# Softmax-weight transpose moved from TensorE to VectorE block transposes plus SBUF-to-SBUF DMAs, with PSUM pools and pipeline lags re-arranged

A Trainium2 kernel in Tile, reviewed for correctness before it was run.

## The reference

~~~python
import numpy as np
import jax
import jax.numpy as jnp
def _softmax(x, axis=-1):
    return jax.nn.softmax(x, axis=axis)
def _gelu(x):
    return jax.nn.gelu(x, approximate=True)
def _silu(x):
    return jax.nn.silu(x)
def _sigmoid(x):
    return jax.nn.sigmoid(x)
def _layernorm(x, axis=-1, eps=1e-05):
    m = jnp.mean(x, axis=axis, keepdims=True)
    v = jnp.var(x, axis=axis, keepdims=True)
    return (x - m) / jnp.sqrt(v + eps)
def _scatter_add(tgt, idx, src, axis=0):
    return tgt.at[idx].add(src)
def _segment_sum(src, seg, n):
    return jax.ops.segment_sum(src, seg, n)
kernel_name = 'mk_prb_d1_jaxref_r8_0d6f52'
def setup_inputs(seed: int=0):
    np.random.seed(seed)
    _w = jnp.asarray
    def _L0_attn_setup():
        import jax, jax.numpy as jnp
        import numpy as np
        DIM_IN, DIM_K, DIM_V, N_QUERY = (128, 128, 128, 8)
        def _kaiming_uniform(key, shape):
            fan_in = shape[-2] if len(shape) > 1 else shape[-1]
            gain = 1.0 / np.sqrt(3.0)
            bound = gain * np.sqrt(3.0 / fan_in)
            return jax.random.uniform(key, shape, jnp.float32, -bound, bound)
        key = jax.random.key(seed)
        kx, kq, kk, kv, ko = jax.random.split(key, 5)
        x = jax.random.normal(kx, (4, 256, DIM_IN), dtype=jnp.float32)
        proj_q = _kaiming_uniform(kq, (N_QUERY, DIM_IN, DIM_K))
        proj_k = _kaiming_uniform(kk, (DIM_IN, DIM_K))
        proj_v = _kaiming_uniform(kv, (DIM_IN, DIM_V))
        proj_o = _kaiming_uniform(ko, (N_QUERY, DIM_IN, DIM_V))
        return {'x': x, 'proj_q': proj_q, 'proj_k': proj_k, 'proj_v': proj_v, 'proj_o': proj_o}
    _L0_attn_in = _L0_attn_setup()
    def _L0_ffn_setup():
        import jax, jax.numpy as jnp
        import numpy as np
        A, M, H = (4, 128, 128)
        E, N = (8, 512)
        key = jax.random.key(seed)
        kx, k1, k2 = jax.random.split(key, 3)
        x = jax.random.normal(kx, (A, M, H), dtype=jnp.float32)
        w1 = jax.random.normal(k1, (E, H, N), dtype=jnp.float32) * 0.02
        w2 = jax.random.normal(k2, (E, N, H), dtype=jnp.float32) * 0.02
        return {'x': x, 'w1': w1, 'w2': w2}
    _L0_ffn_in = _L0_ffn_setup()
    _d = {'L0_attn_x': _L0_attn_in['x'], 'L0_attn_proj_q': _L0_attn_in['proj_q'], 'L0_attn_proj_k': _L0_attn_in['proj_k'], 'L0_attn_proj_v': _L0_attn_in['proj_v'], 'L0_attn_proj_o': _L0_attn_in['proj_o'], 'L0_ffn_w1': _L0_ffn_in['w1'], 'L0_ffn_w2': _L0_ffn_in['w2']}
    _x0 = _d['L0_attn_x']
    _d['L0_attn_x'] = jax.random.normal(jax.random.fold_in(jax.random.key(seed), 1), (8, 1024, 128), dtype=_x0.dtype)
    del _x0
    return _d
def reference(L0_attn_x, L0_attn_proj_q, L0_attn_proj_k, L0_attn_proj_v, L0_attn_proj_o, L0_ffn_w1, L0_ffn_w2):
    def _L0_attn_ref(x, proj_q, proj_k, proj_v, proj_o):
        import jax, jax.numpy as jnp
        import numpy as np
        DIM_IN, DIM_K, DIM_V, N_QUERY = (128, 128, 128, 8)
        def _kaiming_uniform(key, shape):
            fan_in = shape[-2] if len(shape) > 1 else shape[-1]
            gain = 1.0 / np.sqrt(3.0)
            bound = gain * np.sqrt(3.0 / fan_in)
            return jax.random.uniform(key, shape, jnp.float32, -bound, bound)
        Q = jnp.einsum('bnd,hdk->bhnk', x, proj_q)
        K = jnp.einsum('bmd,dk->bmk', x, proj_k)
        V = jnp.einsum('bmd,dv->bmv', x, proj_v)
        logits = jnp.einsum('bhnk,bmk->bhnm', Q, K)
        weights = jax.nn.softmax(logits, axis=-1)
        O = jnp.einsum('bhnm,bmv->bhnv', weights, V)
        Y = jnp.einsum('bhnv,hdv->bnd', O, proj_o)
        return Y
    def _L0_ffn_ref(x, w1, w2):
        import jax, jax.numpy as jnp
        import numpy as np
        A, M, H = (4, 128, 128)
        E, N = (8, 512)
        mid = jnp.einsum('amh,ehn->aemn', x, w1)
        out = jnp.einsum('aemn,enh->amh', mid, w2)
        return out
    x = L0_attn_x
    xn = _layernorm(x, axis=-1)
    x = x + _L0_attn_ref(xn, L0_attn_proj_q, L0_attn_proj_k, L0_attn_proj_v, L0_attn_proj_o) + _L0_ffn_ref(xn, L0_ffn_w1, L0_ffn_w2)
    return x
_drawn_inputs = setup_inputs
def setup_inputs(seed=0):
    import zlib
    import numpy as np
    out = dict(_drawn_inputs(seed))
    spreads = {}
    factors = {}
    for name, (base, spread) in spreads.items():
        noise = np.random.default_rng([zlib.crc32(name.encode()), seed]).standard_normal(out[name].shape)
        drawn = base * np.exp(spread * noise) if base else spread * noise
        out[name] = jnp.asarray(drawn.astype(out[name].dtype))
    for name, factor in factors.items():
        out[name] = (out[name] * factor).astype(out[name].dtype)
    return out
~~~

## The kernel before

This version passed the check below.

~~~python
from collections import deque
from contextlib import ExitStack
import concourse.bass as bass
import concourse.tile as tile
from concourse import mybir
from concourse.bass import ts
from concourse.masks import make_identity
from concourse._compat import with_exitstack
F32 = mybir.dt.float32
AF = mybir.ActivationFunctionType
ALU = mybir.AluOpType
AX = mybir.AxisListType
PSUM = bass.MemoryType.PSUM
@with_exitstack
def kernel_body(
    ctx: ExitStack,
    tc: tile.TileContext,
    x: bass.AP,
    proj_q: bass.AP,
    proj_k: bass.AP,
    proj_v: bass.AP,
    proj_o: bass.AP,
    w1: bass.AP,
    w2: bass.AP,
    out: bass.AP,
):
    nc = tc.nc
    P = 128
    EPS = 1e-5
    B, S, D = x.shape
    H = proj_q.shape[0]
    NE, _, NF = w1.shape
    NB = S // P
    GN = 4
    GS = GN * P
    NG = NB // GN
    NFC = NF // P
    assert D == P and S % GS == 0 and NF == GS
    const = ctx.enter_context(tc.tile_pool(name="const", bufs=1))
    batch = ctx.enter_context(tc.tile_pool(name="batch", bufs=2))
    work = ctx.enter_context(tc.tile_pool(name="work", bufs=2))
    small = ctx.enter_context(tc.tile_pool(name="small", bufs=4))
    ps_sc = ctx.enter_context(tc.tile_pool(name="ps_sc", bufs=2, space=PSUM))
    ps_tr = ctx.enter_context(tc.tile_pool(name="ps_tr", bufs=2, space=PSUM))
    ps_o = ctx.enter_context(tc.tile_pool(name="ps_o", bufs=1, space=PSUM))
    ps_m = ctx.enter_context(tc.tile_pool(name="ps_m", bufs=1, space=PSUM))
    xs, xns, xnTs, kTs, vs, accs, qTs = {}, {}, {}, {}, {}, {}, {}
    def load_x(b):
        xs[b] = batch.tile([P, NB, D], F32, tag="x", name=f"x_{b}")
        nc.sync.dma_start(xs[b], x[b].rearrange("(c p) d -> p c d", p=P))
    load_x(0)
    wk = const.tile([P, P], F32, tag="wk", name="wk")
    wv = const.tile([P, P], F32, tag="wv", name="wv")
    wq = const.tile([P, H, P], F32, tag="wq", name="wq")
    wo = const.tile([P, H, P], F32, tag="wo", name="wo")
    w1s = const.tile([P, NE, NF], F32, tag="w1s", name="w1s")
    w2s = const.tile([P, NE, NFC, D], F32, tag="w2s", name="w2s")
    nc.sync.dma_start(wk, proj_k)
    nc.sync.dma_start(wq, proj_q.rearrange("h d k -> d h k"))
    nc.sync.dma_start(wv, proj_v)
    nc.sync.dma_start(wo, proj_o.rearrange("h d v -> d h v"))
    nc.sync.dma_start(w1s, w1.rearrange("e h n -> h e n"))
    nc.sync.dma_start(w2s, w2.rearrange("e (c p) h -> p e c h", p=P))
    ident = const.tile([P, P], F32, tag="ident", name="ident")
    make_identity(nc, ident)
    eps = const.tile([P, 1], F32, tag="eps", name="eps")
    nc.gpsimd.memset(eps, EPS)
    woT = const.tile([P, H, P], F32, tag="woT", name="woT")
    w1T = const.tile([P, NE, NFC, P], F32, tag="w1T", name="w1T")
    wf = const.tile([P, P], F32, tag="wf", name="wf")
    def misc(name):
        return ps_m.tile([P, GN, P], F32, tag="misc", name=name)
    def flat(t):
        return t.rearrange("p c x -> p (c x)")
    def out_weights(g):
        def run():
            pt = misc(f"pwo_{g}")
            for c in range(GN):
                nc.tensor.transpose(pt[:, c, :], wo[:, g * GN + c, :], ident)
            nc.scalar.copy(woT[:, ts(g, GN), :], pt)
        return run
    def ffn_weights_t(e):
        def run():
            pt = misc(f"pw1_{e}")
            for c in range(NFC):
                nc.tensor.transpose(pt[:, c, :], w1s[:, e, ts(c, P)], ident)
            nc.scalar.copy(w1T[:, e], pt)
        return run
    def ffn_weights():
        pw = misc("pwf")
        for i in range(NE * NFC):
            e, c = divmod(i, NFC)
            nc.tensor.matmul(
                pw[:, 0, :],
                lhsT=w1T[:, e, c, :],
                rhs=w2s[:, e, c, :],
                start=(i == 0),
                stop=(i == NE * NFC - 1),
            )
        nc.vector.tensor_copy(wf, pw[:, 0, :])
    def ffn(b, g):
        def run():
            pf = misc(f"pf_{b}_{g}")
            for c in range(GN):
                nc.tensor.matmul(
                    pf[:, c, :],
                    lhsT=xnTs[b][:, ts(g * GN + c, P)],
                    rhs=wf,
                    start=True,
                    stop=True,
                )
            a = accs[b][:, ts(g, GN), :]
            nc.vector.tensor_add(a, pf, a)
        return run
    def layernorm(b):
        def run():
            st = small.tile([P, NB, 6], F32, tag="st", name=f"st_{b}")
            mv = small.tile([P, NB, 2], F32, tag="mv", name=f"mv_{b}")
            sd = small.tile([P, NB], F32, tag="sd", name=f"sd_{b}")
            rstd = small.tile([P, NB], F32, tag="rstd", name=f"rstd_{b}")
            for c in range(NB):
                nc.vector.bn_stats(st[:, c, :], xs[b][:, c, :])
                nc.vector.bn_aggr(mv[:, c, :], st[:, c, :])
            nc.scalar.activation(sd, mv[:, :, 1], AF.Sqrt, bias=eps)
            nc.vector.reciprocal(rstd, sd)
            xns[b] = batch.tile([P, NB, D], F32, tag="xn", name=f"xn_{b}")
            for c in range(NB):
                nc.gpsimd.tensor_scalar(
                    xns[b][:, c, :],
                    xs[b][:, c, :],
                    mv[:, c, 0:1],
                    rstd[:, c : c + 1],
                    ALU.subtract,
                    ALU.mult,
                )
            xnTs[b] = batch.tile([P, S], F32, tag="xnT", name=f"xnT_{b}")
            kTs[b] = batch.tile([P, S], F32, tag="kT", name=f"kT_{b}")
            vs[b] = batch.tile([P, NB, P], F32, tag="v", name=f"v_{b}")
            accs[b] = batch.tile([P, NB, D], F32, tag="acc", name=f"acc_{b}")
        return run
    def xn_t(b, g):
        def run():
            pt = misc(f"pxn_{b}_{g}")
            for c in range(GN):
                nc.tensor.transpose(pt[:, c, :], xns[b][:, g * GN + c, :], ident)
            nc.scalar.copy(xnTs[b][:, ts(g, GS)], flat(pt))
        return run
    def keys(b, g):
        def run():
            pk = misc(f"pk_{b}_{g}")
            nc.tensor.matmul(
                flat(pk), lhsT=wk, rhs=xnTs[b][:, ts(g, GS)], start=True, stop=True
            )
            nc.vector.tensor_copy(kTs[b][:, ts(g, GS)], flat(pk))
        return run
    def values(b, g):
        def run():
            pv = misc(f"pv_{b}_{g}")
            for c in range(GN):
                nc.tensor.matmul(
                    pv[:, c, :],
                    lhsT=xnTs[b][:, ts(g * GN + c, P)],
                    rhs=wv,
                    start=True,
                    stop=True,
                )
            nc.scalar.copy(vs[b][:, ts(g, GN), :], pv)
        return run
    def queries(b, h, g):
        def run():
            if g == 0:
                qTs[b, h] = work.tile([P, S], F32, tag="qT", name=f"qT_{b}_{h}")
            pq = misc(f"pq_{b}_{h}_{g}")
            nc.tensor.matmul(
                flat(pq), lhsT=wq[:, h, :], rhs=xnTs[b][:, ts(g, GS)], start=True, stop=True
            )
            nc.vector.tensor_copy(qTs[b, h][:, ts(g, GS)], flat(pq))
        return run
    def prepare(b):
        return (
            [layernorm(b)]
            + [xn_t(b, g) for g in range(NG)]
            + [keys(b, g) for g in range(NG)]
            + [values(b, g) for g in range(NG)]
        )
    steps = [(b, h, n) for b in range(B) for h in range(H) for n in range(NB)]
    groups = [(b, h, g) for b in range(B) for h in range(H) for g in range(NG)]
    es, sums, eTs, oTs, pos = {}, {}, {}, {}, {}
    def logits(i):
        b, h, n = steps[i]
        k, j = divmod(i, GN)
        if j == 0:
            sums[k] = small.tile([P, GN], F32, tag="sums", name=f"sums_{k}")
        pl = ps_sc.tile([P, S], F32, tag="sc", name=f"pl_{i}")
        for g in range(NG):
            nc.tensor.matmul(
                pl[:, ts(g, GS)],
                lhsT=qTs[b, h][:, ts(n, P)],
                rhs=kTs[b][:, ts(g, GS)],
                start=True,
                stop=True,
            )
        nmax = small.tile([P, 1], F32, tag="nmax", name=f"nmax_{i}")
        nc.vector.reduce_max(nmax, pl, AX.X, negate=True)
        es[i] = work.tile([P, S], F32, tag="e", name=f"e_{i}", bufs=3)
        nc.scalar.activation(
            es[i], pl, AF.Exp, bias=nmax, accum_out=sums[k][:, j : j + 1]
        )
    def weights_t(i):
        k, j = divmod(i, GN)
        if j == 0:
            eTs[k] = work.tile([P, NB, GS], F32, tag="eT", name=f"eT_{k}")
        e = es.pop(i)
        for g in range(NG):
            pt = ps_tr.tile([P, GN, P], F32, tag="tr", name=f"pt_{i}_{g}")
            for c in range(GN):
                nc.tensor.transpose(pt[:, c, :], e[:, ts(g * GN + c, P)], ident)
            dst = eTs[k][:, ts(g, GN), ts(j, P)]
            if g % 2 == 0:
                nc.vector.tensor_copy(dst, pt)
            else:
                nc.scalar.copy(dst, pt)
    def weighted_values(k, part):
        b, h, g = groups[k]
        if part == 0:
            pos[k] = ps_o.tile([P, GS], F32, tag="o", name=f"po_{k}")
        per = NB // GN
        for m in range(part * per, (part + 1) * per):
            nc.tensor.matmul(
                pos[k],
                lhsT=vs[b][:, m, :],
                rhs=eTs[k][:, m, :],
                start=(m == 0),
                stop=(m == NB - 1),
            )
        if part == GN - 1:
            oTs[k] = work.tile([P, GS], F32, tag="oT", name=f"oT_{k}")
            nc.vector.tensor_copy(oTs[k], pos.pop(k))
            del eTs[k]
    def project_out(k):
        b, h, g = groups[k]
        oT = oTs.pop(k)
        py = misc(f"py_{k}")
        for c in range(GN):
            nc.tensor.matmul(
                py[:, c, :], lhsT=oT[:, ts(c, P)], rhs=woT[:, h, :], start=True, stop=True
            )
        rinv = small.tile([P, GN], F32, tag="rinv", name=f"rinv_{k}")
        nc.vector.reciprocal(rinv, sums.pop(k))
        for c in range(GN):
            a = accs[b][:, g * GN + c, :]
            nc.vector.scalar_tensor_tensor(
                a,
                py[:, c, :],
                rinv[:, c : c + 1],
                xs[b][:, g * GN + c, :] if h == 0 else a,
                ALU.mult,
                ALU.add,
            )
        if h == H - 1:
            nc.sync.dma_start(
                out[b].rearrange("(c p) d -> p c d", p=P)[:, ts(g, GN), :],
                accs[b][:, ts(g, GN), :],
            )
    for task in prepare(0) + [queries(0, 0, g) for g in range(NG)]:
        task()
    tasks = deque([out_weights(g) for g in range(H // GN)])
    tasks.extend(ffn_weights_t(e) for e in range(NE))
    tasks.append(ffn_weights)
    for i in range(len(steps) + GN + 2):
        if i < len(steps):
            b, h, n = steps[i]
            if n == 0 and h == H // 4 and b + 1 < B:
                load_x(b + 1)
            if n == 0 and h == H // 2 and b + 1 < B:
                tasks.extend(prepare(b + 1))
            if n == 6 and h == 1:
                tasks.extend(ffn(b, g) for g in range(NG))
            if n == 0 and i + NB < len(steps):
                b2, h2, _ = steps[i + NB]
                tasks.extendleft(queries(b2, h2, g) for g in reversed(range(NG)))
            logits(i)
        k, r = divmod(i - (2 * GN + 1), GN)
        if r == 0 and k >= 0:
            project_out(k)
        elif tasks:
            tasks.popleft()()
        if 0 <= i - 1 < len(steps):
            weights_t(i - 1)
        k, part = divmod(i - (GN + 1), GN)
        if 0 <= k < len(groups):
            weighted_values(k, part)
    assert not tasks and not es and not eTs and not oTs
_INS = [
    "L0_attn_x",
    "L0_attn_proj_q",
    "L0_attn_proj_k",
    "L0_attn_proj_v",
    "L0_attn_proj_o",
    "L0_ffn_w1",
    "L0_ffn_w2",
]
_OUTS = [((8, 1024, 128), "float32")]
def kernel(**inputs):
    import numpy as _np
    import concourse.bacc as _bacc
    import concourse.tile as _tile
    from concourse import mybir as _mybir
    from concourse.bass_utils import run_bass_kernel_spmd as _run
    nc = _bacc.Bacc("TRN2", target_bir_lowering=False, num_devices=1)
    arrays, args = {}, []
    for name in _INS:
        a = _np.ascontiguousarray(inputs[name])
        arrays[f"in_{name}_dram"] = a
        args.append(nc.dram_tensor(f"in_{name}_dram", a.shape, _mybir.dt.from_np(a.dtype), kind="ExternalInput").ap())
    for i, (shape, dtype) in enumerate(_OUTS):
        dt = _mybir.dt.from_np(_np.dtype(dtype))
        args.append(nc.dram_tensor(f"out_{i}_dram", shape, dt, kind="ExternalOutput").ap())
    with _tile.TileContext(nc) as tc:
        kernel_body(tc, *args)
    r = _run(nc, [arrays], core_ids=[0])
    got = tuple(r.results[0][f"out_{i}_dram"] for i in range(len(_OUTS)))
    return got[0]
~~~

## The change

The change takes the transposes of the exponentiated logits off TensorE. VectorE transposes each 32×32 block into a staging tile `turned`, and sixteen DMAs per group of four query blocks then carry the blocks across partition quadrants into `eT`. The PSUM banks this frees go to double buffering of the weighted-value accumulator and the miscellaneous tile, and some PSUM evacuations move from VectorE to ScalarE. The later pipeline stages are delayed through `LAG` so that the DMAs have time to land before the weighted-value matmuls read them.

~~~diff
--- before.py
+++ after.py
@@ -34,17 +34,19 @@
     GN = 4
     GS = GN * P
     NG = NB // GN
     NFC = NF // P
+    Q = 32
+    NQ = P // Q
+    NC = NB
     assert D == P and S % GS == 0 and NF == GS
     const = ctx.enter_context(tc.tile_pool(name="const", bufs=1))
     batch = ctx.enter_context(tc.tile_pool(name="batch", bufs=2))
     work = ctx.enter_context(tc.tile_pool(name="work", bufs=2))
     small = ctx.enter_context(tc.tile_pool(name="small", bufs=4))
     ps_sc = ctx.enter_context(tc.tile_pool(name="ps_sc", bufs=2, space=PSUM))
-    ps_tr = ctx.enter_context(tc.tile_pool(name="ps_tr", bufs=2, space=PSUM))
-    ps_o = ctx.enter_context(tc.tile_pool(name="ps_o", bufs=1, space=PSUM))
-    ps_m = ctx.enter_context(tc.tile_pool(name="ps_m", bufs=1, space=PSUM))
+    ps_o = ctx.enter_context(tc.tile_pool(name="ps_o", bufs=2, space=PSUM))
+    ps_m = ctx.enter_context(tc.tile_pool(name="ps_m", bufs=2, space=PSUM))
     xs, xns, xnTs, kTs, vs, accs, qTs = {}, {}, {}, {}, {}, {}, {}
     def load_x(b):
         xs[b] = batch.tile([P, NB, D], F32, tag="x", name=f"x_{b}")
         nc.sync.dma_start(xs[b], x[b].rearrange("(c p) d -> p c d", p=P))
@@ -173,9 +175,9 @@
             pq = misc(f"pq_{b}_{h}_{g}")
             nc.tensor.matmul(
                 flat(pq), lhsT=wq[:, h, :], rhs=xnTs[b][:, ts(g, GS)], start=True, stop=True
             )
-            nc.vector.tensor_copy(qTs[b, h][:, ts(g, GS)], flat(pq))
+            nc.scalar.copy(qTs[b, h][:, ts(g, GS)], flat(pq))
         return run
     def prepare(b):
         return (
             [layernorm(b)]
@@ -184,9 +186,9 @@
             + [values(b, g) for g in range(NG)]
         )
     steps = [(b, h, n) for b in range(B) for h in range(H) for n in range(NB)]
     groups = [(b, h, g) for b in range(B) for h in range(H) for g in range(NG)]
-    es, sums, eTs, oTs, pos = {}, {}, {}, {}, {}
+    es, sums, turned, eTs, oTs, pos = {}, {}, {}, {}, {}, {}
     def logits(i):
         b, h, n = steps[i]
         k, j = divmod(i, GN)
         if j == 0:
@@ -208,19 +210,21 @@
         )
     def weights_t(i):
         k, j = divmod(i, GN)
         if j == 0:
-            eTs[k] = work.tile([P, NB, GS], F32, tag="eT", name=f"eT_{k}")
-        e = es.pop(i)
-        for g in range(NG):
-            pt = ps_tr.tile([P, GN, P], F32, tag="tr", name=f"pt_{i}_{g}")
-            for c in range(GN):
-                nc.tensor.transpose(pt[:, c, :], e[:, ts(g * GN + c, P)], ident)
-            dst = eTs[k][:, ts(g, GN), ts(j, P)]
-            if g % 2 == 0:
-                nc.vector.tensor_copy(dst, pt)
-            else:
-                nc.scalar.copy(dst, pt)
+            turned[k] = work.tile([P, NQ, NC, GN, Q], F32, tag="turned", name=f"turned_{k}")
+        nc.vector.transpose(
+            turned[k].rearrange("p k c t q -> p c k t q")[:, :, :, j, :],
+            es.pop(i).rearrange("p (c k q) -> p c k q", k=NQ, q=Q),
+        )
+        if j == GN - 1:
+            move_blocks(k)
+    def move_blocks(k):
+        src = turned.pop(k)
+        eTs[k] = work.tile([P, NQ, NC, GN, Q], F32, tag="eT", name=f"eT_{k}")
+        for r in range(NQ):
+            for d in range(NQ):
+                nc.sync.dma_start(eTs[k][ts(d, Q), r], src[ts(r, Q), d])
     def weighted_values(k, part):
         b, h, g = groups[k]
         if part == 0:
             pos[k] = ps_o.tile([P, GS], F32, tag="o", name=f"po_{k}")
@@ -228,15 +232,18 @@
         for m in range(part * per, (part + 1) * per):
             nc.tensor.matmul(
                 pos[k],
                 lhsT=vs[b][:, m, :],
-                rhs=eTs[k][:, m, :],
+                rhs=eTs[k][:, :, m],
                 start=(m == 0),
                 stop=(m == NB - 1),
             )
         if part == GN - 1:
             oTs[k] = work.tile([P, GS], F32, tag="oT", name=f"oT_{k}")
-            nc.vector.tensor_copy(oTs[k], pos.pop(k))
+            nc.scalar.copy(
+                oTs[k].rearrange("v (t r q) -> v r t q", t=GN, q=Q),
+                pos.pop(k).rearrange("v (r t q) -> v r t q", r=NQ, q=Q),
+            )
             del eTs[k]
     def project_out(k):
         b, h, g = groups[k]
         oT = oTs.pop(k)
@@ -266,9 +273,10 @@
         task()
     tasks = deque([out_weights(g) for g in range(H // GN)])
     tasks.extend(ffn_weights_t(e) for e in range(NE))
     tasks.append(ffn_weights)
-    for i in range(len(steps) + GN + 2):
+    LAG = 2 * GN
+    for i in range(len(steps) + LAG + 2):
         if i < len(steps):
             b, h, n = steps[i]
             if n == 0 and h == H // 4 and b + 1 < B:
                 load_x(b + 1)
@@ -279,16 +287,16 @@
             if n == 0 and i + NB < len(steps):
                 b2, h2, _ = steps[i + NB]
                 tasks.extendleft(queries(b2, h2, g) for g in reversed(range(NG)))
             logits(i)
-        k, r = divmod(i - (2 * GN + 1), GN)
+        k, r = divmod(i - (LAG + GN), GN)
         if r == 0 and k >= 0:
             project_out(k)
         elif tasks:
             tasks.popleft()()
         if 0 <= i - 1 < len(steps):
             weights_t(i - 1)
-        k, part = divmod(i - (GN + 1), GN)
+        k, part = divmod(i - LAG, GN)
         if 0 <= k < len(groups):
             weighted_values(k, part)
     assert not tasks and not es and not eTs and not oTs
 _INS = [
~~~

## The check

The check is the build for the chip, then a run in the instruction-level simulator with its race detector on. The run must end, and the outputs must be finite and agree with the reference within bounds. The ways it can end:

A. it passes
B. a data race: two accesses to the same memory (SBUF, PSUM or DRAM) that nothing orders, a PSUM bank conflict among them
C. a semaphore race: a wait that different increments can meet, or an increment or clear that is not ordered with a wait and can change what the wait sees
D. deadlock or hang: instructions wait on each other for ever, whether the build finds the cycle, the simulator stops, or the run times out
E. NaN or inf turns up in an output or on the way
F. wrong values: finite, but they differ from the reference by more than the check allows
G. a read of memory that was never written or still holds another tile's data, or an access out of bounds
H. the build refuses the kernel: no space, an operand or instruction that the hardware rules do not allow, or a check of the builder such as low-precision accumulation
I. the chip stops the program with an error

## The review, before the run

**Layout of the new transpose: safe.** After the block transpose, `turned[32a+i, kk, c, j, q]` holds the weight of query `32a+q` for key `128c+32kk+i`. `nc.sync.dma_start(eTs[k][ts(d, Q), r], src[ts(r, Q), d])` puts it at `eT[32d+i, r, c, t, q]`. Partition is then the key offset, and `eTs[k][:, :, m]` streams the queries in (r, t, q) order. The ScalarE copy permutes them back to (t, r, q), so `oT[:, ts(c, P)]`, `sums` and `rinv` agree. DMA partitions come from dim 0 only.

**Space: fits.** Const is about 62 KiB and batch 48. Work is 8+12+32+32+4 = 88, and small is at most about 4. The total is near 202 KiB, against roughly 208 usable according to the Trainium skill's "SBUF — State Buffer". PSUM is 4+2+2 = 8 banks.

**Slots: safe.**
- `eT[k]` is last read at i=4k+11, and `eT[k+2]` is first written at 4k+12.
- `sums[k]` is read at 4k+12, while k+3 takes the fourth slot. k+4 starts at 4k+16.
- `oT` is written at 4k+11 and read at 4k+12.
- `qT` for the next head runs by n=2, before its logits.
- The loop ends at i=521; the last `project_out(127)` is at 520.

**Operand forms: some doubt.** The transpose has three free dims on both sides. The matmul has a 4-D rhs against a 2-D output of equal count (512). Both are expressible, but a builder check on shapes could refuse them.

**Least trusted: `ffn(b, g)` against `project_out`, through `accs[b]`.** No tile is passed from one to the other in a way that forces initialisation first. Only the trip number does. `project_out` with h == 0 initialises `a` from `xs`, while `ffn` runs `nc.vector.tensor_add(a, pf, a)`. The ffn tasks are still queued by `if n == 6 and h == 1`, at i=64b+14.

- Before: `project_out(16b)` ran at 64b+9 and `project_out(16b+1)` at 64b+13. Both halves were initialised before trip 64b+14.
- After: `divmod(i - (LAG + GN), GN)` with LAG=8 moves them to 64b+12 and 64b+16. The second now falls after the tasks are queued.

Batch 0 is protected by its backlog. Trip 13 runs `ffn_weights_t(6)`, 14 runs `ffn_weights_t(7)` and 15 runs `ffn_weights`. Trip 16 is `project_out(1)`, and 17–18 are queries. `ffn(0,0)` comes at 19 and `ffn(0,1)` at 21, both late enough.

For b ≥ 1 there is no backlog. The seven `prepare(b)` tasks drain within two heads of the previous batch, and the head-2 queries run at 64b+9 and 64b+10. At 64b+14, `ffn(b,0)` runs, after its initialisation at 64b+12. At 64b+15, r=3, so `ffn(b,1)` runs. It reads `accs[b][:, 4:8, :]` one trip before `project_out(16b+1)` first writes it.

Dependency tracking follows code order. The later overwrite is correctly ordered behind the add, so this is not a race, and nothing moves the initialisation earlier.

For b=1 (trip 79) those chunks are never-written NaN if `accs[1]` takes the untouched second slot. They are bytes of `accs[0]` if the released first slot is reused. From b=2 on, with two slots, they hold an earlier batch's accumulator, which the simulator refuses to read.

If nothing stopped the run, the h == 0 write would replace the bad sum with finite data. The FFN term would be missing from the second half of every batch after the first. That leaves E and F as alternatives, but the bad read precedes any output comparison. The remedy would be to queue the ffn tasks after trip 64b+16, for example at h == 2.

**Races, semaphores, deadlock: nothing found.** All waits are generated, and each slot's last reader precedes the next writer in code order. Numerics are unchanged fp32.

A 4%, B 2%, C 1%, D 2%, E 25%, F 8%, G 46%, H 11%, I 1%.

Forecast: G.

## The result

The version read memory that it had not written, or went out of bounds.

~~~text
RuntimeError: Attempt to read data for sbuf tensor acc_1_928 (id: 152) accessed memory that's uninitialized
~~~

## The repair

A later version passed the same check. Against the failing version:

~~~diff
--- before.py
+++ after.py
@@ -282,7 +282,7 @@
                 load_x(b + 1)
             if n == 0 and h == H // 2 and b + 1 < B:
                 tasks.extend(prepare(b + 1))
-            if n == 6 and h == 1:
+            if n == 0 and h == 3:
                 tasks.extend(ffn(b, g) for g in range(NG))
             if n == 0 and i + NB < len(steps):
                 b2, h2, _ = steps[i + NB]
~~~

## Why

The fault is an order between two writers of `accs[b]` that the code keeps only by counting trips. `project_out` with h == 0 is the initialiser: it writes `a` from `xs[b]` and reads no old value. `ffn(b, g)` adds in place with `nc.vector.tensor_add(a, pf, a)`, so it needs `a` to be written already. The change delayed the initialiser and left the line that queues the reader, `if n == 6 and h == 1:`, as it was.

With H = 8, NB = 8, GN = 4 and NG = 2, a step is i = 64b + 8h + n and a group is k = 16b + 2h + g. The ffn tasks are queued at trip 64b + 14.

- Before, `divmod(i - (2 * GN + 1), GN)` ran `project_out(k)` at trip 4k + 9. The two h == 0 groups fell at 64b + 9 and 64b + 13, both ahead of trip 64b + 14. The margin was one trip.
- After, `divmod(i - (LAG + GN), GN)` with LAG = 8 runs it at 4k + 12. The groups fall at 64b + 12 and 64b + 16, so the second comes after the tasks are queued.

In batch 0 a backlog hides this. Trips 13, 14 and 15 take the last two `ffn_weights_t` tasks and `ffn_weights`. Trip 16 is `project_out(1)`, and 17 and 18 take the queries for head 3, queued at trip 16. `ffn(0, 0)` runs at 19 and `ffn(0, 1)` at 21.

Batch 1 has no backlog. Its `prepare` tasks, queued at trip 32, are used up by trip 46. The queries queued at trip 72 run at 73 and 74. Trip 76 is `project_out(16)`, which writes chunks 0 to 3 of `accs[1]`. Trip 78 runs `ffn(1, 0)` on those chunks, which is correct. Trip 79 gives r = 3, so `ffn(1, 1)` runs and reads chunks 4 to 7. Their initialiser, `project_out(17)`, comes at trip 80.

The tile is named `acc_1`, the tensor in the message. It is the second tile of a tag with two buffers, so a slot nobody had used fits the word "uninitialized".

Tile cannot mend this. It keeps the order in which the code states the accesses, and the code states the read first.

The repair queues the tasks at `if n == 0 and h == 3:`, trip 64b + 24. That trip is itself a `project_out` trip, and the next two take queries. `ffn(b, 0)` therefore runs at 64b + 27 and `ffn(b, 1)` at 64b + 29, in batch 0 as well. Both follow 64b + 16, and both precede the first store of the batch at 64b + 68. This is a cure: the add now lands on an initialised accumulator and its result is kept. It still rests on trip counts, with more margin.

That one line is the whole repair. The VectorE block transpose, the sixteen DMAs per group, the permuted ScalarE copy, the PSUM pools and `LAG` itself stand unchanged in the version that passed, so none of them fails this check once the ffn tasks are queued later.

The message names the tensor but not the instruction, the chunk or the trip; those come from the count above. No run shows what output the failing version would have given had the read been allowed.

## On a chip

Yes: `project_out` for h == 0 would overwrite the early sum with `xs` plus the head-0 term, so the FFN term would be missing from rows 512 to 1023 of batches 1 to 7, finite and with no error raised. This rests on the code and was not run.

## The review in hindsight

The review was right in both cause and letter. The deciding step was to recompute the trip of `project_out` from the new `divmod` and set it against the unchanged `if n == 6 and h == 1:`, then to walk the task queue for batch 0 and batch 1 separately. That walk placed `ffn(1, 1)` at trip 79, one trip before its initialiser, and showed why batch 0 escapes.

The review left open whether the bytes would be never-written or left over from `accs[0]`; the message reports them as uninitialized. It gave G only 46%, although its own trace had already established a read ahead of the first write, with only the manner of detection in doubt. Its slot list also omits `turned`, the new double-buffered tile. By count that tile is safe: `turned[k]` is last read by the moves at trip 4k + 4, and `turned[k+2]` is first written at 4k + 9.

Its suggested remedy, queueing at h == 2, also works by count: with `n == 0` the tasks would be queued at trip 64b + 16, which `project_out` itself takes. That was not run.

## What to carry to other kernels

When a pipeline lag changes, recompute the trip of every stage and compare it with each fixed trip condition elsewhere in the loop, above all where one stage initialises a buffer that another updates in place. Walk a task queue for a later batch too, because a start-up backlog can hide in the first batch an order that the steady state breaks. Tile's tracking keeps the order the code gives to dependent accesses of the same bytes and will not move an initialisation ahead of a read that is written first.
